# A change to a kernel

A Trainium2 kernel in Tile for eight cores. Each change is traced through the code before it is run; then its result is given, and at the end why.

## The inputs

From the reference program:

~~~python
kernel_name = 'mk_seq_postln_d1_jaxref_r8_8f351b'
~~~

The reference program's inputs, by name, type and shape, before any split over the cores:

~~~text
L0_attn_x: bfloat16 [8, 512, 128]
L0_attn_Wq: bfloat16 [128, 1024]
L0_attn_Wk: bfloat16 [128, 1024]
L0_attn_Wv: bfloat16 [128, 1024]
L0_attn_Wo: bfloat16 [1024, 128]
L0_attn_null_k: bfloat16 [1, 16, 1, 64]
L0_attn_null_v: bfloat16 [1, 16, 1, 64]
L0_attn_logit_scale: bfloat16 [16]
L0_ffn_wg: bfloat16 [32, 128]
L0_ffn_w1: bfloat16 [32, 128, 128]
L0_ffn_w2: bfloat16 [32, 128, 128]
L0_ffn_w3: bfloat16 [32, 128, 128]
L0_ffn_sw1: bfloat16 [128, 128]
L0_ffn_sw2: bfloat16 [128, 128]
L0_ffn_sw3: bfloat16 [128, 128]
~~~

## The kernel

This version passes the check below. Lines that stand in the diff are not repeated here, as marked.

~~~python
# ... lines 1 to 5 stand in the diff
BF16 = mybir.dt.bfloat16
ACT = mybir.ActivationFunctionType
ALU = mybir.AluOpType
AX = mybir.AxisListType
T, C, H, D = 512, 128, 16, 64
# ... lines 11 to 21 stand in the diff
    nc = tc.nc
    x_d = ins["L0_attn_x"]
    out_d = outs[0]
    with contextlib.ExitStack() as es:
        cp = es.enter_context(tc.sbuf_pool(name="const", bufs=1))
# ... lines 27 to 347 stand in the diff
~~~

## The check

Each version is built for the chip and then run in the instruction-level simulator with its race detector on. The run must end, and the outputs must be finite and agree with the reference within bounds. A version can fail by a data race, a semaphore race, a deadlock, NaN or inf, wrong values, a read of memory that it has not written, or a refusal by the build. The simulator fills memory that was never written with NaN and refuses most reads of bytes that still belong to an earlier tile. Tile gives a tile its slot at its first write; tiles of one tag take their slots in the order in which the code first writes them, while other ready work may be reordered; a deadlock over slots is found when the kernel is built.

## Change 1, to the kernel above

~~~diff
--- before.py
+++ after.py
@@ -1,5 +1,4 @@
 import contextlib
-import math
 import concourse.bass as bass
 from concourse import mybir
 F32 = mybir.dt.float32
@@ -11,11 +10,12 @@
 NT = 4
 E, K, G = 32, 4, 8
 CAP = 640
-SHIFT = 50.0
+SHIFT = 55.0
 EPS = 1e-5
-GROUPS = [list(range(0, 6)), list(range(6, 12)), list(range(12, 16))]
-OFF = [0, 512, 896, 1152]
 RG = [list(range(8))]
+OFFA = [0, 256]
+OFFB = [384, 640, 896, 1152]
+ORDER = ["A0", "B0", "A1", "B1", "A2", "A3", "B2", "A4", "A5", "B3", "A6", "A7", "B4", "B5", "B6", "B7"]
 def input_shard_spec():
     return {"L0_attn_x": (("core_a", "core_b", "hbm"), None, None)}
 def kernel(tc, ins, outs):
@@ -27,321 +27,439 @@
         wk = es.enter_context(tc.sbuf_pool(name="work", bufs=2))
         at_es = contextlib.ExitStack()
         at = at_es.enter_context(tc.sbuf_pool(name="att", bufs=1))
-        x_sb = cp.tile([128, NT, C], BF16, name="x_sb")
-        nc.sync.dma_start(out=x_sb[:], in_=x_d[0].rearrange("(i p) c -> p i c", p=128))
-        ls16 = cp.tile([128, H], BF16, name="ls16")
-        nc.scalar.dma_start(out=ls16[:], in_=ins["L0_attn_logit_scale"][:].unsqueeze(0).to_broadcast([128, H]))
+        pa = es.enter_context(tc.psum_pool(name="pa", bufs=2))
+        x_sb = at.tile([128, NT, C], BF16, name="x_sb")
         wq = at.tile([128, H, D], BF16, name="wq")
         wkk = at.tile([128, H * D], BF16, name="wkk")
         wv = at.tile([128, H * D], BF16, name="wv")
         wqf = wq[:].rearrange("p h d -> p (h d)")
-        nc.scalar.dma_start(out=wqf, in_=ins["L0_attn_Wq"][:, :])
-        nc.sync.dma_start(out=wkk[:], in_=ins["L0_attn_Wk"][:, :])
-        nc.sync.dma_start(out=wv[:], in_=ins["L0_attn_Wv"][:, :])
+        ls16 = at.tile([128, H], BF16, name="ls16")
         nkb = at.tile([128, H, D], BF16, name="nkb")
-        nc.scalar.dma_start(out=nkb[:], in_=ins["L0_attn_null_k"][0, :, 0, :].unsqueeze(0).to_broadcast([128, H, D]))
         nv_raw = at.tile([16, H, 65], BF16, name="nv_raw")
-        nc.vector.memset(nv_raw[:], 1.0)
-        nc.scalar.dma_start(out=nv_raw[:, :, 0:64],
-                            in_=ins["L0_attn_null_v"][0, :, 0, :].unsqueeze(0).to_broadcast([16, H, D]))
         wo = at.tile([128, 8, C], BF16, name="wo")
-        nc.scalar.dma_start(out=wo[:], in_=ins["L0_attn_Wo"].rearrange("(k p) c -> p k c", p=128))
-        wg_n = cp.tile([32, C], BF16, name="wg_n")
-        nc.scalar.dma_start(out=wg_n[:], in_=ins["L0_ffn_wg"][:, :])
+        wg_n = at.tile([32, C], BF16, name="wg_n")
         w1 = cp.tile([128, E + 1, 128], BF16, name="w1")
         w3 = cp.tile([128, E + 1, 128], BF16, name="w3")
         w2 = cp.tile([128, E + 1, 128], BF16, name="w2")
+        z1 = cp.tile([128, 1], F32, name="z1")
+        z2 = cp.tile([128, 1], F32, name="z2")
+        nc.vector.memset(z1[:], 0.0)
+        nc.sync.dma_start(out=x_sb[:], in_=x_d[0].rearrange("(i p) c -> p i c", p=128))
+        nc.scalar.dma_start(out=wqf[:, 0:256], in_=ins["L0_attn_Wq"][:, 0:256])
+        nc.sync.dma_start(out=wkk[:, 0:256], in_=ins["L0_attn_Wk"][:, 0:256])
+        nc.scalar.dma_start(out=ls16[:], in_=ins["L0_attn_logit_scale"][:].unsqueeze(0).to_broadcast([128, H]))
+        nc.sync.dma_start(out=wv[:], in_=ins["L0_attn_Wv"][:, :])
+        nc.scalar.dma_start(out=wqf[:, 256:1024], in_=ins["L0_attn_Wq"][:, 256:1024])
+        nc.sync.dma_start(out=wkk[:, 256:1024], in_=ins["L0_attn_Wk"][:, 256:1024])
+        nc.scalar.dma_start(out=nkb[:], in_=ins["L0_attn_null_k"][0, :, 0, :].unsqueeze(0).to_broadcast([128, H, D]))
+        nc.gpsimd.memset(nv_raw[:, :, 64:65], 1.0)
+        nc.sync.dma_start(out=nv_raw[:, :, 0:64],
+                          in_=ins["L0_attn_null_v"][0, :, 0, :].unsqueeze(0).to_broadcast([16, H, D]))
+        nc.scalar.activation(z2[:], z1[:], ACT.Exp)
+        nc.sync.dma_start(out=wo[:], in_=ins["L0_attn_Wo"].rearrange("(k p) c -> p k c", p=128))
+        nc.sync.dma_start(out=wg_n[:], in_=ins["L0_ffn_wg"][:, :])
+        for c0 in range(0, E, 8):
+            for (w, nm) in ((w1, "L0_ffn_w1"), (w3, "L0_ffn_w3")):
+                nc.sync.dma_start(out=w[:, c0:c0 + 8, :], in_=ins[nm][c0:c0 + 8].rearrange("e d h -> d e h"))
         for (w, sh) in ((w1, "L0_ffn_sw1"), (w3, "L0_ffn_sw3"), (w2, "L0_ffn_sw2")):
             nc.sync.dma_start(out=w[:, E, :], in_=ins[sh][:, :])
         for c0 in range(0, E, 8):
-            for (w, nm) in ((w1, "L0_ffn_w1"), (w3, "L0_ffn_w3"), (w2, "L0_ffn_w2")):
-                nc.sync.dma_start(out=w[:, c0:c0 + 8, :], in_=ins[nm][c0:c0 + 8].rearrange("e d h -> d e h"))
+            nc.sync.dma_start(out=w2[:, c0:c0 + 8, :], in_=ins["L0_ffn_w2"][c0:c0 + 8].rearrange("e d h -> d e h"))
         ones = cp.tile([128, 128], BF16, name="ones")
         nc.gpsimd.memset(ones[:], 1.0)
         ident = cp.tile([128, 128], BF16, name="ident")
         nc.gpsimd.affine_select(out=ident[:], in_=ones[:], compare_op=ALU.is_equal, fill=0.0, base=0,
                                 pattern=[[-1, 128]], channel_multiplier=1)
-        qs = cp.tile([128, 8], F32, name="qs")
-        lsv = ls16[:].rearrange("p (j two) -> p two j", two=2)
-        nc.gpsimd.tensor_copy(qs[0:64, :], lsv[0:64, 0, :])
-        nc.gpsimd.tensor_copy(qs[64:128, :], lsv[64:128, 1, :])
-        nc.scalar.activation(qs[:], qs[:], ACT.Exp)
-        qs16 = cp.tile([128, H], F32, name="qs16")
-        nc.scalar.activation(qs16[:], ls16[:], ACT.Exp)
-        wnp = at.tile([128, H, D], F32, name="wnp")
-        nc.gpsimd.tensor_tensor(wnp[:], wq[:], nkb[:], ALU.mult)
+        vaug = at.tile([128, NT, H, 65], BF16, name="vaug")
+        nc.vector.memset(vaug[:, :, :, 64:65], 1.0)
         nvbd = at.tile([128, H, 65], BF16, name="nvbd")
         nc.vector.memset(nvbd[:], 0.0)
         wnb = at.tile([128, 2, 128], BF16, name="wnb")
         nc.vector.memset(wnb[:], 0.0)
-        vaug = at.tile([128, NT, H, 65], BF16, name="vaug")
-        nc.vector.memset(vaug[:, :, :, 64:65], 1.0)
+        qs = at.tile([128, 8, 2], F32, name="qs")
+        qs16 = at.tile([128, H], F32, name="qs16")
+        nc.vector.memset(qs[:], 1.0)
+        nc.scalar.activation(qs16[:], ls16[:], ACT.Exp)
+        qv = qs16[:].rearrange("p (j two) -> p two j", two=2)
+        nc.vector.tensor_scalar(qs[0:64, :, 0], qv[0:64, 0, :], 0.125, None, ALU.mult)
+        nc.vector.tensor_scalar(qs[64:128, :, 0], qv[64:128, 1, :], 0.125, None, ALU.mult)
+        wnp = at.tile([128, H, D], F32, name="wnp")
+        nc.gpsimd.tensor_tensor(wnp[:], wq[:], nkb[:], ALU.mult)
+        nc.gpsimd.tensor_tensor(wnp[:, :, 0:32], wnp[:, :, 0:32], wnp[:, :, 32:64], ALU.add)
         nc.gpsimd.affine_select(out=nvbd[0:16], in_=nv_raw[:], compare_op=ALU.is_equal, fill=0.0, base=0,
                                 pattern=[[-1, H], [0, 65]], channel_multiplier=1)
         upper = cp.tile([128, 128], BF16, name="upper")
-        nc.gpsimd.affine_select(out=upper[:], in_=ones[:], compare_op=ALU.is_ge, fill=0.0, base=0,
-                                pattern=[[1, 128]], channel_multiplier=-1)
-        rt = cp.tile([128, 8, 8], F32, name="rt")
-        nc.gpsimd.memset(rt[:], 1.0)
-        nc.gpsimd.affine_select(out=rt[:], in_=rt[:], compare_op=ALU.is_gt, fill=0.0, base=0,
-                                pattern=[[1, 8], [-1, 8]], channel_multiplier=0)
+        identf = cp.tile([128, 128], F32, name="identf")
         half = cp.tile([128, 4], F32, name="half")
-        nc.gpsimd.memset(half[:], -0.5)
         epst = cp.tile([128, 1], F32, name="epst")
-        nc.gpsimd.memset(epst[:], EPS)
-        pid = nc.vector.partition_id()
+        rmask = cp.tile([128, 128], F32, name="rmask")
+        rt = cp.tile([128, 8], F32, name="rt")
+        def late_consts():
+            nc.gpsimd.affine_select(out=upper[:], in_=ones[:], compare_op=ALU.is_ge, fill=0.0, base=0,
+                                    pattern=[[1, 128]], channel_multiplier=-1)
+            nc.gpsimd.tensor_copy(identf[:], ident[:])
+            nc.gpsimd.memset(half[:], -0.5)
+            nc.gpsimd.memset(epst[:], EPS)
+            nc.gpsimd.memset(rt[:], 1.0 / 16.0)
+            nc.gpsimd.affine_select(out=rt[:], in_=rt[:], compare_op=ALU.is_gt, fill=0.0, base=0,
+                                    pattern=[[16, 8]], channel_multiplier=-1)
+            pid = nc.vector.partition_id()
+            nc.vector.tensor_copy(rmask[:], rt[:, bass.ds(pid, 1)].to_broadcast([128, 128]))
         xT = at.tile([128, T], BF16, name="xT")
-        qT = at.tile([128, 8, T], BF16, name="qT")
-        kT = at.tile([128, 8, T], BF16, name="kT")
+        qk = at.tile([128, 8, 2, T], BF16, name="qk")
         pT = at.tile([128, 8, 2, 1280], BF16, name="pT")
         pnull = at.tile([128, T], BF16, name="pnull")
-        rl = at.tile([128, NT, H], F32, name="rl")
-        yn = at.tile([128, NT, H, D], BF16, name="yn")
-        yT = at.tile([128, NT, 8, 128], BF16, name="yT")
+        rl = at.tile([128, 8, NT, 2], F32, name="rl")
+        yn = at.tile([128, 8, NT, 2, D], BF16, name="yn")
+        yT = at.tile([128, 8, T], BF16, name="yT")
         xr = at.tile([128, NT, C], F32, name="xr")
         x1 = at.tile([128, NT, C], F32, name="x1")
-        x1b = at.tile([128, NT, 2, C], BF16, name="x1b")
-        x1T = cp.tile([128, 2, T], BF16, name="x1T")
-        wgT = cp.tile([128, E], BF16, name="wgT")
-        with tc.psum_pool(name="pa", bufs=2) as pa:
-            ps = pa.tile([128, T], BF16, name="ps_xT", tag="y")
-            for i in range(NT):
-                nc.tensor.transpose(ps[:, i * 128:(i + 1) * 128], x_sb[:, i, :], ident[:])
-            nc.vector.tensor_copy(xT[:], ps[:])
-            def proj(p):
-                q = pa.tile([128, T], F32, name="pq", tag="pj")
-                nc.tensor.matmul(q[:], wqf[:, p * 128:(p + 1) * 128], xT[:], start=True, stop=True)
-                nc.vector.tensor_scalar(qT[:, p, :], q[:], qs[:, p:p + 1], 0.125, ALU.mult, ALU.mult)
-                k = pa.tile([128, T], F32, name="pk", tag="pj")
-                nc.tensor.matmul(k[:], wkk[:, p * 128:(p + 1) * 128], xT[:], start=True, stop=True)
-                nc.vector.tensor_copy(kT[:, p, :], k[:])
-            def vproj(i):
-                for hf in range(2):
-                    v = pa.tile([128, T], F32, name="pv", tag="pj")
-                    nc.tensor.matmul(v[:], xT[:, i * 128:(i + 1) * 128], wv[:, hf * 512:(hf + 1) * 512],
-                                     start=True, stop=True)
-                    nc.vector.tensor_copy(vaug[:, i, hf * 8:hf * 8 + 8, 0:64], v[:].rearrange("p (h d) -> p h d", d=64))
-            def scores(p):
-                for blk in ((0,), (1,), (2, 3)):
-                    sc = pa.tile([128, 2, T], F32, name="sc", tag="sc")
-                    o = 0
-                    for j in blk:
-                        n = T - 128 * j
-                        for hh in range(2):
-                            r = slice(64 * hh, 64 * hh + 64)
-                            nc.tensor.matmul(sc[:, hh, o:o + n], kT[r, p, j * 128:(j + 1) * 128], qT[r, p, j * 128:T],
-                                             start=True, stop=True)
-                        o += n
-                    nc.scalar.activation(pT[:, p, :, OFF[blk[0]]:OFF[blk[0]] + o], sc[:, :, 0:o], ACT.Exp, bias=-SHIFT)
-                    for j in blk:
-                        dv = pT[:, p, :, OFF[j]:OFF[j] + 128]
+        x1b = cp.tile([128, 2, T], BF16, name="x1b")
+        x1f = cp.tile([128, T], F32, name="x1f")
+        wgT = cp.tile([128, E], F32, name="wgT")
+        ps = pa.tile([128, T], BF16, name="ps_xT", tag="y")
+        for i in range(NT):
+            nc.tensor.transpose(ps[:, i * 128:(i + 1) * 128], x_sb[:, i, :], ident[:])
+        nc.vector.tensor_copy(xT[:], ps[:])
+        def proj(p):
+            q = pa.tile([128, 2, T], F32, name="pq", tag="pj", bufs=1)
+            nc.tensor.matmul(q[:, 0, :], wqf[:, p * 128:(p + 1) * 128], xT[:], start=True, stop=True)
+            nc.tensor.matmul(q[:, 1, :], wkk[:, p * 128:(p + 1) * 128], xT[:], start=True, stop=True)
+            nc.vector.tensor_tensor(qk[:, p, :, :], q[:], qs[:, p, :].unsqueeze(2).to_broadcast([128, 2, T]), ALU.mult)
+        def vproj(i, eng=None):
+            v = pa.tile([128, 2, T], F32, name="pv", tag="pj", bufs=1)
+            for hf in range(2):
+                nc.tensor.matmul(v[:, hf, :], xT[:, i * 128:(i + 1) * 128], wv[:, hf * 512:(hf + 1) * 512],
+                                 start=True, stop=True)
+            dst = vaug[:, i, :, 0:64]
+            src = v[:].rearrange("p f (h d) -> p (f h) d", d=64)
+            if eng == "act":
+                nc.scalar.copy(dst, src)
+            else:
+                nc.vector.tensor_copy(dst, src)
+        def scores(u):
+            p = int(u[1])
+            if u[0] == "A":
+                ops = [[(0, 0, 256, 0), (1, 128, 256, 256)]]
+            else:
+                ops = [[(0, 256, 512, 384), (1, 256, 512, 640)], [(2, 256, 512, 896), (3, 384, 512, 1152)]]
+            for blocks in ops:
+                sc = pa.tile([128, 2, T], F32, name="sc", tag="sc")
+                o = 0
+                for (j, t0, t1, off) in blocks:
+                    for hh in range(2):
+                        r = slice(64 * hh, 64 * hh + 64)
+                        nc.tensor.matmul(sc[:, hh, o:o + t1 - t0], qk[r, p, 1, j * 128:(j + 1) * 128], qk[r, p, 0, t0:t1],
+                                         start=True, stop=True)
+                    o += t1 - t0
+                off0 = blocks[0][3]
+                nc.scalar.activation(pT[:, p, :, off0:off0 + o], sc[:, :, 0:o], ACT.Exp, bias=-SHIFT)
+                for (j, t0, t1, off) in blocks:
+                    if t0 == j * 128:
+                        dv = pT[:, p, :, off:off + 128]
                         nc.gpsimd.affine_select(out=dv, in_=dv, compare_op=ALU.is_ge, fill=0.0, base=0,
                                                 pattern=[[0, 2], [1, 128]], channel_multiplier=-1)
-            def av(gi, i):
-                g = GROUPS[gi]
-                ng = len(g)
-                yp = pa.tile([128, 6, 65], F32, name="yp", tag="y")
-                for a, h in enumerate(g):
+        def blk(p, hh, j, i):
+            if i < 2:
+                o = OFFA[j] + (i * 128 - (0, 128)[j])
+            else:
+                o = OFFB[j] + (i * 128 - (256, 256, 256, 384)[j])
+            return pT[:, p, hh, o:o + 128]
+        def av(u):
+            p = int(u[1])
+            i0 = 0 if u[0] == "A" else 2
+            yp = pa.tile([128, 2, 2, 65], F32, name="yp", tag="y")
+            first = True
+            for ii in range(2):
+                i = i0 + ii
+                for hh in range(2):
                     for j in range(i + 1):
-                        o = OFF[j] + (i - j) * 128
-                        nc.tensor.matmul(yp[:, a, :], pT[:, h // 2, h % 2, o:o + 128], vaug[:, j, h, :],
-                                         start=(a == 0 and j == 0), stop=False, skip_group_check=True)
-                nc.tensor.matmul(yp[:, 0:ng, :], pnull[:, i * 128:(i + 1) * 128], nvbd[:, g[0]:g[0] + ng, :],
+                        nc.tensor.matmul(yp[:, ii, hh, :], blk(p, hh, j, i), vaug[:, j, 2 * p + hh, :],
+                                         start=first, stop=False, skip_group_check=True)
+                        first = False
+                nc.tensor.matmul(yp[:, ii, :, :], pnull[:, i * 128:(i + 1) * 128], nvbd[:, 2 * p:2 * p + 2, :],
                                  start=False, stop=True, skip_group_check=True)
-                r = rl[:, i, g[0]:g[0] + ng].unsqueeze(2)
-                nc.vector.reciprocal(r, yp[:, 0:ng, 64:65])
-                nc.vector.tensor_tensor(yn[:, i, g[0]:g[0] + ng, :], yp[:, 0:ng, 0:64], r.to_broadcast([128, ng, 64]), ALU.mult)
-            def null_key():
-                wn = at.tile([128, H], F32, name="wn")
-                nc.vector.reduce_sum(wn[:], wnp[:], axis=AX.X)
-                nc.vector.scalar_tensor_tensor(wn[:], wn[:], 0.125, qs16[:], ALU.mult, ALU.mult)
-                nc.vector.tensor_copy(wnb[:, 0, 0:H], wn[:])
-                nc.vector.tensor_tensor(wnb[:, 1, 0:H], wn[:], wnb[:, 0, 0:H], ALU.subtract)
-                np_ = pa.tile([128, T], F32, name="np_", tag="y")
-                for q in range(2):
-                    nc.tensor.matmul(np_[:], wnb[:, q, :], xT[:], start=(q == 0), stop=(q == 1))
-                nc.scalar.activation(pnull[:], np_[:], ACT.Exp, bias=-SHIFT)
-            proj(0)
-            proj(1)
+            r = rl[:, p, i0:i0 + 2, :].unsqueeze(3)
+            nc.vector.reciprocal(r, yp[:, :, :, 64:65])
+            nc.vector.tensor_tensor(yn[:, p, i0:i0 + 2, :, :], yp[:, :, :, 0:64], r.to_broadcast([128, 2, 2, 64]), ALU.mult)
+        def tr(u, eng="act"):
+            p = int(u[1])
+            i0 = 0 if u[0] == "A" else 2
+            tp = pa.tile([128, 2, 128], BF16, name="tp", tag="y")
+            for ii in range(2):
+                nc.tensor.transpose(tp[:, ii, :], yn[:, p, i0 + ii, :, :], ident[:])
+            dst = yT[:, p, i0 * 128:(i0 + 2) * 128]
+            src = tp[:].rearrange("p a b -> p (a b)")
+            if eng == "act":
+                nc.scalar.copy(dst, src)
+            else:
+                nc.vector.tensor_copy(dst, src)
+        def wo_mm(ao, hf, p, first):
+            for ii in range(2):
+                i = 2 * hf + ii
+                nc.tensor.matmul(ao[:, ii, :], yT[:, p, i * 128:(i + 1) * 128], wo[:, p, :],
+                                 start=(first and ii == 0), stop=(p == 7), skip_group_check=True)
+        def ln1(hf, ao):
+            s2 = slice(2 * hf, 2 * hf + 2)
+            nc.vector.tensor_tensor(xr[:, s2, :], ao, x_sb[:, s2, :], ALU.add)
+            st = wk.tile([128, 2, 6], F32, name="st", tag="st")
+            mv = wk.tile([128, 2, 2], F32, name="mv", tag="mv")
+            rs = wk.tile([128, 2], F32, name="rs", tag="rs")
+            for ii in range(2):
+                nc.vector.bn_stats(st[:, ii, :], xr[:, 2 * hf + ii, :])
+            for ii in range(2):
+                nc.vector.bn_aggr(mv[:, ii, :], st[:, ii, :])
+            nc.vector.tensor_scalar(rs[:], mv[:, :, 1], EPS, None, ALU.add)
+            nc.gpsimd.tensor_tensor(rs[:], rs[:], half[:, 0:2], ALU.pow)
+            for ii in range(2):
+                nc.vector.tensor_scalar(x1[:, 2 * hf + ii, :], xr[:, 2 * hf + ii, :], mv[:, ii, 0:1], rs[:, ii:ii + 1],
+                                        ALU.subtract, ALU.mult)
+            xp = pa.tile([128, 2, 128], F32, name="xp", tag="y")
+            for ii in range(2):
+                nc.tensor.transpose(xp[:, ii, :], x1[:, 2 * hf + ii, :], identf[:])
+            hs = slice(hf * 256, hf * 256 + 256)
+            xpf = xp[:].rearrange("p a b -> p (a b)")
+            nc.scalar.copy(x1b[:, 0, hs], xpf)
+            nc.vector.tensor_copy(x1f[:, hs], xpf)
+            nc.gpsimd.tensor_tensor(x1b[:, 1, hs], x1f[:, hs], x1b[:, 0, hs], ALU.subtract)
+        def null_key():
+            wn = at.tile([128, H], F32, name="wn")
+            nc.vector.reduce_sum(wn[:], wnp[:, :, 0:32], axis=AX.X)
+            nc.vector.scalar_tensor_tensor(wn[:], wn[:], 0.125, qs16[:], ALU.mult, ALU.mult)
+            nc.vector.tensor_copy(wnb[:, 0, 0:H], wn[:])
+            nc.vector.tensor_tensor(wnb[:, 1, 0:H], wn[:], wnb[:, 0, 0:H], ALU.subtract)
+            np_ = pa.tile([128, T], F32, name="np_", tag="y")
+            for q in range(2):
+                nc.tensor.matmul(np_[:], wnb[:, q, :], xT[:], start=(q == 0), stop=(q == 1))
+            nc.scalar.activation(pnull[:], np_[:], ACT.Exp, bias=-SHIFT)
+        proj(0)
+        ao_b = None
+        pend_y, pend_x = [], []
+        nproj, nv = 1, 0
+        for n, u in enumerate(ORDER):
+            scores(u)
+            while nproj < 8 and any(int(w[1]) >= nproj for w in ORDER[n + 1:n + 3]):
+                proj(nproj)
+                nproj += 1
+            if n in (0, 1, 3, 5):
+                vproj(nv, "act" if n < 1 else None)
+                nv += 1
+            if n == 2:
+                null_key()
+            if n == 4:
+                late_consts()
+            pend_y.append(u)
+            if n >= 3:
+                for _ in range(2 if len(pend_y) > 3 else 1):
+                    w = pend_y.pop(0)
+                    for w2_ in pend_x:
+                        tr(w2_)
+                    pend_x = [w]
+                    av(w)
+            if n == 13:
+                wps = pa.tile([128, E], BF16, name="wps", tag="y")
+                nc.tensor.transpose(wps[:], wg_n[:], ident[0:32, 0:32])
+                nc.vector.tensor_copy(wgT[:], wps[:])
+                ao_a = pa.tile([128, 2, C], F32, name="ao_a", tag="y")
+                for p in range(8):
+                    wo_mm(ao_a, 0, p, p == 0)
+                ln1(0, ao_a[:])
+        assert nproj == 8 and nv == 4
+        ao_b = pa.tile([128, 2, T], F32, name="ao_b", tag="pj", bufs=1)
+        aob = ao_b[:, 0, 0:256].rearrange("p (a c) -> p a c", a=2)
+        with tc.high_priority():
+            while pend_y:
+                w = pend_y.pop(0)
+                for w2_ in pend_x:
+                    tr(w2_)
+                pend_x = [w]
+                av(w)
+            for w2_ in pend_x:
+                tr(w2_)
             for p in range(8):
-                scores(p)
-                if p + 2 < 8:
-                    proj(p + 2)
-                if p < 4:
-                    vproj(p)
-                if p == 2:
-                    null_key()
-                if p == 3:
-                    av(0, 0)
-                    av(0, 1)
-                if p == 4:
-                    av(0, 2)
-                    av(0, 3)
-                if p == 6:
-                    av(1, 0)
-                    av(1, 1)
-                if p == 7:
-                    av(1, 2)
-                    av(1, 3)
-            wps = pa.tile([128, E], BF16, name="wps", tag="pj")
-            nc.tensor.transpose(wps[:], wg_n[:], ident[0:32, 0:32])
-            nc.vector.tensor_copy(wgT[:], wps[:])
-            for i in range(NT):
-                av(2, i)
-                tp = pa.tile([128, 8, 128], BF16, name="tp", tag="sc")
-                for kk in range(8):
-                    nc.tensor.transpose(tp[:, kk, :], yn[:, i, 2 * kk:2 * kk + 2, :], ident[:])
-                nc.scalar.copy(yT[:, i, :, :], tp[:])
-                ao = pa.tile([128, C], F32, name="ao", tag="pj")
-                for kk in range(8):
-                    nc.tensor.matmul(ao[:], yT[:, i, kk, :], wo[:, kk, :], start=(kk == 0), stop=(kk == 7))
-                nc.vector.tensor_tensor(xr[:, i, :], ao[:], x_sb[:, i, :], ALU.add)
-                st = wk.tile([128, 6], F32, name="st", tag="st")
-                mv = wk.tile([128, 2], F32, name="mv", tag="mv")
-                rs = wk.tile([128, 1], F32, name="rs", tag="rs")
-                nc.vector.bn_stats(st[:], xr[:, i, :])
-                nc.vector.bn_aggr(mv[:], st[:])
-                nc.vector.tensor_scalar(rs[:], mv[:, 1:2], EPS, None, ALU.add)
-                nc.gpsimd.tensor_tensor(rs[:], rs[:], half[:, 0:1], ALU.pow)
-                nc.vector.tensor_scalar(x1[:, i, :], xr[:, i, :], mv[:, 0:1], rs[:], ALU.subtract, ALU.mult)
-                nc.scalar.copy(x1b[:, i, 0, :], x1[:, i, :])
-                nc.vector.tensor_tensor(x1b[:, i, 1, :], x1[:, i, :], x1b[:, i, 0, :], ALU.subtract)
-                xp = pa.tile([128, 2, 128], BF16, name="xp", tag="pj")
-                for q in range(2):
-                    nc.tensor.transpose(xp[:, q, :], x1b[:, i, q, :], ident[:])
-                nc.scalar.copy(x1T[:, :, i * 128:(i + 1) * 128], xp[:])
+                wo_mm(aob, 1, p, p == 0)
+            ln1(1, aob)
+        gm = cp.tile([128, NT, G], F32, name="gm")
+        gs = cp.tile([128, NT, 8], F32, name="gs")
+        pen = cp.tile([128, NT, G], F32, name="pen")
+        ex = cp.tile([128, NT, E], F32, name="ex")
+        ex2 = cp.tile([128, NT, E], F32, name="ex2")
+        mk = cp.tile([128, NT, E], F32, name="mk")
+        ms = cp.tile([128, NT, 8], F32, name="ms")
+        sel = cp.tile([128, NT, E], BF16, name="sel")
+        zz = cp.tile([128, NT], F32, name="zz")
+        gt = cp.tile([128, NT, E], F32, name="gt")
+        s4 = cp.tile([128, NT], F32, name="s4")
+        nm = cp.tile([128, NT], F32, name="nm")
+        lgs = {}
+        def gate_sel(hf):
+            s2 = slice(2 * hf, 2 * hf + 2)
+            lg = pa.tile([128, 2, E], F32, name="lg_ps", tag="y")
+            for ii in range(2):
+                i = 2 * hf + ii
+                nc.tensor.matmul(lg[:, ii, :], x1f[:, i * 128:(i + 1) * 128], wgT[:], start=True, stop=True)
+            nc.vector.tensor_reduce(gm[:, s2, :], lg[:].rearrange("p i (g m) -> p i g m", m=4), AX.X, ALU.max)
+            for ii in range(2):
+                nc.vector.max(gs[:, 2 * hf + ii, :], gm[:, 2 * hf + ii, :])
+            for ii in range(2):
+                i = 2 * hf + ii
+                nc.vector.tensor_scalar(pen[:, i, :], gm[:, i, :], gs[:, i, 3:4], -1e30, ALU.is_lt, ALU.mult)
+            nc.vector.tensor_tensor(mk[:, s2, :].rearrange("p i (g m) -> p (i g) m", m=4),
+                                    lg[:].rearrange("p i (g m) -> p (i g) m", m=4),
+                                    pen[:, s2, :].rearrange("p i g -> p (i g)").unsqueeze(2).to_broadcast([128, 2 * G, 4]), ALU.add)
+            for ii in range(2):
+                nc.vector.max(ms[:, 2 * hf + ii, :], mk[:, 2 * hf + ii, :])
+            nc.vector.tensor_tensor(sel[:, s2, :], mk[:, s2, :], ms[:, s2, 3:4].to_broadcast([128, 2, E]), ALU.is_ge)
+            nc.vector.tensor_tensor(ex[:, s2, :], lg[:], gs[:, s2, 0:1].to_broadcast([128, 2, E]), ALU.subtract)
+        def gate_w(hf):
+            s2 = slice(2 * hf, 2 * hf + 2)
+            nc.scalar.activation(ex[:, s2, :], ex[:, s2, :], ACT.Tanh, scale=0.5)
+            nc.vector.tensor_scalar(ex2[:, s2, :], ex[:, s2, :], -1.0, 1.0, ALU.mult, ALU.add)
+            nc.vector.scalar_tensor_tensor(ex[:, s2, :], ex[:, s2, :], 1.0, ex2[:, s2, :], ALU.add, ALU.divide)
+            nc.vector.reduce_sum(zz[:, s2], ex[:, s2, :], axis=AX.X)
+            nc.vector.tensor_tensor(gt[:, s2, :], ex[:, s2, :], sel[:, s2, :], ALU.mult)
+            nc.vector.reduce_sum(s4[:, s2], gt[:, s2, :], axis=AX.X)
+            nc.vector.scalar_tensor_tensor(s4[:, s2], zz[:, s2], 1e-9, s4[:, s2], ALU.mult, ALU.add)
+            nc.vector.reciprocal(s4[:, s2], s4[:, s2])
+            nc.vector.tensor_tensor(gt[:, s2, :], gt[:, s2, :], s4[:, s2].unsqueeze(2).to_broadcast([128, 2, E]), ALU.mult)
         at_es.close()
         mo = es.enter_context(tc.sbuf_pool(name="moe", bufs=1, reuse_waits="tile"))
         gall = mo.tile([128, E, T], BF16, name="gall")
         gdr = nc.dram_tensor("gate_rows", [E, T], BF16)
         mine = [mo.tile([128, 2 * C], BF16, name=f"mine{q}") for q in range(2)]
         every = [mo.tile([128, 8, 2 * C], BF16, name=f"every{q}") for q in range(2)]
-        with tc.psum_pool(name="pb", bufs=1, reuse_waits="tile") as pb, tc.sbuf_pool(name="ub", bufs=4, reuse_waits="tile") as ub:
-            hps = {}
-            us = {}
-            order = [E] + list(range(E))
-            def up(n):
-                e = order[n]
-                hp = pb.tile([128, 2, T], F32, name="hp", tag="hp", bufs=3)
-                nc.tensor.matmul(hp[:, 0, :], w1[:, e, :], x1T[:, 0, :], start=True, stop=True)
-                nc.tensor.matmul(hp[:, 1, :], w3[:, e, :], x1T[:, 0, :], start=True, stop=True)
-                s = ub.tile([128, T], BF16, name="s", tag="s", bufs=4)
-                nc.scalar.activation(s[:], hp[:, 0, :], ACT.Silu)
-                u = ub.tile([128, T], BF16, name="u", tag="u", bufs=22)
+        ub = es.enter_context(tc.sbuf_pool(name="ub", bufs=4, reuse_waits="tile"))
+        us = {}
+        ntile = [0]
+        def hp_tile():
+            n = ntile[0] % 3
+            ntile[0] += 1
+            if n == 2:
+                return pa.tile([128, 2, T], F32, name="hpj", tag="pj", bufs=1)
+            return pa.tile([128, 2, T], F32, name="hsc", tag="sc")
+        def parts(un):
+            kind, c = un
+            if kind == "S":
+                return [(E, 0, 512, 0)]
+            t0 = 0 if kind == "A" else 256
+            return [(2 * c, t0, 256, 0), (2 * c + 1, t0, 256, 256)]
+        def up(un, pool_u=False):
+            hp = hp_tile()
+            for w_, (q, w) in enumerate(((0, w1), (1, w3))):
+                for (e, t0, n, o) in parts(un):
+                    nc.tensor.matmul(hp[:, q, o:o + n], w[:, e, :], x1b[:, 0, t0:t0 + n], start=True, stop=True)
+            s = ub.tile([128, T], BF16, name="s", tag="s", bufs=4)
+            nc.scalar.activation(s[:], hp[:, 0, :], ACT.Silu)
+            u = ub.tile([128, T], BF16, name="u", tag="u", bufs=26)
+            if pool_u:
+                h3 = ub.tile([128, T], BF16, name="h3", tag="h3", bufs=3)
+                nc.scalar.copy(h3[:], hp[:, 1, :])
+                nc.gpsimd.tensor_tensor(u[:], s[:], h3[:], ALU.mult)
+            else:
                 nc.vector.tensor_tensor(u[:], s[:], hp[:, 1, :], ALU.mult)
-                us[n] = u
-            def gate():
-                lg = pb.tile([128, NT, E], F32, name="lg_ps", tag="hp", bufs=3)
-                for i in range(NT):
-                    for q in range(2):
-                        nc.tensor.matmul(lg[:, i, :], x1T[:, q, i * 128:(i + 1) * 128], wgT[:], start=(q == 0), stop=(q == 1))
-                gm = cp.tile([128, NT, G], F32, name="gm")
-                nc.vector.tensor_reduce(gm[:], lg[:].rearrange("p i (g m) -> p i g m", m=4), AX.X, ALU.max)
-                gs = cp.tile([128, NT, 8], F32, name="gs")
-                for i in range(NT):
-                    nc.vector.max(gs[:, i, :], gm[:, i, :])
-                pen = cp.tile([128, NT, G], F32, name="pen")
-                nc.vector.tensor_tensor(pen[:], gm[:], gs[:, :, 3:4].to_broadcast([128, NT, G]), ALU.is_ge)
-                ex = cp.tile([128, NT, E], F32, name="ex")
-                nc.vector.tensor_tensor(ex[:], lg[:], gs[:, :, 0:1].to_broadcast([128, NT, E]), ALU.subtract)
-                nc.scalar.activation(ex[:], ex[:], ACT.Exp)
-                nc.vector.tensor_scalar(pen[:], pen[:], 1.0, 1e30, ALU.subtract, ALU.mult)
-                mk = cp.tile([128, NT, E], F32, name="mk")
-                nc.vector.tensor_tensor(mk[:].rearrange("p i (g m) -> p (i g) m", m=4), lg[:].rearrange("p i (g m) -> p (i g) m", m=4),
-                                        pen[:].rearrange("p i g -> p (i g)").unsqueeze(2).to_broadcast([128, NT * G, 4]), ALU.add)
-                ms = cp.tile([128, NT, 8], F32, name="ms")
-                for i in range(NT):
-                    nc.vector.max(ms[:, i, :], mk[:, i, :])
-                sel = cp.tile([128, NT, E], BF16, name="sel")
-                nc.vector.tensor_tensor(sel[:], mk[:], ms[:, :, 3:4].to_broadcast([128, NT, E]), ALU.is_ge)
-                cnt_ps = pb.tile([128, E], F32, name="cnt_ps", tag="sm")
-                for i in range(NT):
-                    nc.tensor.matmul(cnt_ps[:], ones[:], sel[:, i, :], start=(i == 0), stop=(i == 3))
-                cnt = cp.tile([128, E], F32, name="cnt")
-                nc.vector.tensor_copy(cnt[:], cnt_ps[:])
-                allc = cp.tile([128, 8, E], F32, name="allc")
-                with tc.collective(replica_groups=RG, shared_outs=[allc[:]], sems=1) as cc:
-                    inc = cc.remote_dma_broadcast_einops(allc[:], cnt[:], remote_sem=cc.sems[0], repeat="R p f -> S p R f")
-                    cc.wait_inc(cc.sems[0], inc, acquire=[allc[:]])
-                zz = cp.tile([128, NT], F32, name="zz")
-                nc.vector.reduce_sum(zz[:], ex[:], axis=AX.X)
-                gt = cp.tile([128, NT, E], F32, name="gt")
-                nc.vector.tensor_tensor(gt[:], ex[:], sel[:], ALU.mult)
-                s4 = cp.tile([128, NT], F32, name="s4")
-                nc.vector.reduce_sum(s4[:], gt[:], axis=AX.X)
-                nc.vector.scalar_tensor_tensor(s4[:], zz[:], 1e-9, s4[:], ALU.mult, ALU.add)
-                nc.vector.reciprocal(s4[:], s4[:])
-                nc.vector.tensor_tensor(gt[:], gt[:], s4[:].unsqueeze(2).to_broadcast([128, NT, E]), ALU.mult)
-                cum = pb.tile([128, NT, E], F32, name="cum", tag="sm")
-                for i in range(NT):
-                    nc.tensor.matmul(cum[:, i, :], upper[:], sel[:, i, :], start=True, stop=(i == 0))
-                    for q in range(i):
-                        nc.tensor.matmul(cum[:, i, :], ones[:], sel[:, q, :], start=False, stop=(q == i - 1))
-                tmp = cp.tile([128, 8, E], F32, name="tmp")
-                nc.vector.tensor_tensor(tmp[:], allc[:],
-                                        rt[:, bass.ds(pid, 1), :].rearrange("p o r -> p (o r)").unsqueeze(2).to_broadcast([128, 8, E]), ALU.mult)
-                base = cp.tile([128, E], F32, name="base")
-                nc.vector.reduce_sum(base[:], tmp[:].rearrange("p r e -> p e r"), axis=AX.X)
-                nc.vector.tensor_scalar(base[:], base[:], -1.0, float(CAP), ALU.mult, ALU.add)
-                kp = cp.tile([128, NT, E], F32, name="kp")
-                nc.vector.tensor_tensor(kp[:], cum[:], base[:].unsqueeze(1).to_broadcast([128, NT, E]), ALU.is_le)
-                gb = cp.tile([128, NT, E], BF16, name="gb")
-                nc.vector.tensor_tensor(gb[:], gt[:], kp[:], ALU.mult)
-                gT_ps = pb.tile([32, T], BF16, name="gT_ps", tag="sm")
-                for i in range(NT):
-                    nc.tensor.transpose(gT_ps[:, i * 128:(i + 1) * 128], gb[:, i, :], ident[:])
-                gT = cp.tile([32, T], BF16, name="gT")
-                nc.vector.tensor_copy(gT[:], gT_ps[:])
-                nc.sync.dma_start(out=gdr[:, :], in_=gT[:])
-                for c0 in range(0, E, 4):
-                    nc.sync.dma_start(out=gall[:, c0:c0 + 4, :], in_=gdr[c0:c0 + 4, :].unsqueeze(0).to_broadcast([128, 4, T]))
-            gate()
-            yacc = pb.tile([128, NT, C], F32, name="yacc")
-            x1v = x1T[:].rearrange("c q (p i) -> c q i p", i=4)
+            us[un] = u
+        with tc.high_priority():
+            gate_sel(0)
+            gate_sel(1)
+            cnt_ps = pa.tile([16, E], F32, name="cnt_ps", tag="y")
             for i in range(NT):
-                for q in range(2):
-                    nc.tensor.matmul(yacc[:, i, :], x1v[:, q, i, :], ident[:], start=(i == 0 and q == 0), stop=False,
-                                     skip_group_check=True)
-            def down(n):
-                e = order[n]
-                u = us.pop(n)
-                if e < E:
-                    v = ub.tile([128, T], BF16, name="v", tag="v", bufs=6)
-                    eng = nc.vector if n % 5 in (1, 3) else nc.gpsimd
-                    eng.tensor_tensor(v[:], u[:], gall[:, e, :], ALU.mult)
-                else:
-                    v = u
-                vv = v[:].rearrange("h (p i) -> h i p", i=4)
-                for i in range(NT):
-                    nc.tensor.matmul(yacc[:, i, :], vv[:, i, :], w2[:, e, :], start=False, stop=(n == E), skip_group_check=True)
-            dn = 0
-            LAG0 = 17
-            for n in range(E + 1):
-                up(n)
-                if n >= LAG0:
-                    for _ in range(2):
-                        if dn < n - 1:
-                            down(dn)
-                            dn += 1
-            while dn <= E:
-                down(dn)
-                dn += 1
-            st2 = cp.tile([128, NT, 6], F32, name="st2")
-            mv2 = cp.tile([128, NT, 2], F32, name="mv2")
-            rs2 = cp.tile([128, NT], F32, name="rs2")
+                nc.tensor.matmul(cnt_ps[:], ones[:, 0:16], sel[:, i, :], start=(i == 0), stop=(i == 3))
+            cnt = cp.tile([128, E], F32, name="cnt")
+            nc.vector.tensor_copy(cnt[0:16, :], cnt_ps[:])
+            allc = cp.tile([128, E], F32, name="allc")
+            with tc.collective(replica_groups=RG, shared_outs=[allc[:]], sems=1) as cc:
+                inc = cc.remote_dma_broadcast_einops(allc[:], cnt[0:16, :], remote_sem=cc.sems[0], repeat="R p f -> S (R p) f")
+                cc.wait_inc(cc.sems[0], inc, acquire=[allc[:]])
+            gate_w(0)
+            gate_w(1)
+            cum = pa.tile([128, NT, E], F32, name="cum", tag="y")
             for i in range(NT):
+                nc.tensor.matmul(cum[:, i, :], upper[:], sel[:, i, :], start=(i == 0), stop=False, skip_group_check=True)
+                for q in range(i):
+                    nc.tensor.matmul(cum[:, i, :], ones[:], sel[:, q, :], start=False, stop=False, skip_group_check=True)
+            nc.tensor.matmul(cum[:], rmask[:], allc[:].unsqueeze(1).to_broadcast([128, NT, E]), start=False, stop=True,
+                             skip_group_check=True)
+            gb = cp.tile([128, NT, E], BF16, name="gb")
+            nc.vector.scalar_tensor_tensor(gb[:], cum[:], float(CAP), gt[:], ALU.is_le, ALU.mult)
+            gT_ps = pa.tile([32, T], BF16, name="gT_ps", tag="y")
+            for i in range(NT):
+                nc.tensor.transpose(gT_ps[:, i * 128:(i + 1) * 128], gb[:, i, :], ident[:])
+            gT = cp.tile([32, T], BF16, name="gT")
+            nc.vector.tensor_copy(gT[:], gT_ps[:])
+            nc.sync.dma_start(out=gdr[:, :], in_=gT[:])
+            for hs in (slice(0, 256), slice(256, 512)):
+                for c0 in range(0, E, 8):
+                    nc.sync.dma_start(out=gall[:, c0:c0 + 8, hs],
+                                      in_=gdr[c0:c0 + 8, hs].unsqueeze(0).to_broadcast([128, 8, 256]))
+        units = [("A", c) for c in range(16)] + [("S", 0)] + [("B", c) for c in range(16)]
+        yacc = None
+        dcount = [0]
+        def down(un, pool_v):
+            u = us.pop(un)
+            kind, c = un
+            if kind == "S":
+                v = u
+            else:
+                v = ub.tile([128, T], BF16, name="v", tag="v", bufs=6)
+                t0 = 0 if kind == "A" else 256
+                eng = nc.gpsimd if pool_v else nc.vector
+                eng.tensor_tensor(v[:].rearrange("p (q t) -> p q t", q=2), u[:].rearrange("p (q t) -> p q t", q=2),
+                                  gall[:, 2 * c:2 * c + 2, t0:t0 + 256], ALU.mult)
+            last = un == ("A", 15) or un == ("B", 15)
+            for (e, t0, n, o) in parts(un):
+                for h0 in range(n // 256):
+                    hf = t0 // 256 + h0
+                    vv = v[:, o + h0 * 256:o + h0 * 256 + 256].rearrange("h (p i) -> h i p", i=2)
+                    for ii in range(2):
+                        nc.tensor.matmul(yacc[:, 2 * hf + ii, :], vv[:, ii, :], w2[:, e, :], start=False,
+                                         stop=(last and e % 2 == 1), skip_group_check=True)
+        ov = out_d.rearrange("r (h p i) c -> h p r (i c)", h=2, i=2)
+        st2 = cp.tile([128, NT, 6], F32, name="st2")
+        mv2 = cp.tile([128, NT, 2], F32, name="mv2")
+        rs2 = cp.tile([128, NT], F32, name="rs2")
+        def ln2(hf):
+            s2 = slice(2 * hf, 2 * hf + 2)
+            for i in (2 * hf, 2 * hf + 1):
                 nc.vector.bn_stats(st2[:, i, :], yacc[:, i, :])
+            for i in (2 * hf, 2 * hf + 1):
                 nc.vector.bn_aggr(mv2[:, i, :], st2[:, i, :])
-            nc.scalar.activation(rs2[:], mv2[:, :, 1], ACT.Sqrt, bias=epst[:])
-            nc.vector.reciprocal(rs2[:], rs2[:])
-            for i in range(NT):
-                nc.vector.tensor_scalar(mine[i // 2][:, (i % 2) * C:(i % 2 + 1) * C], yacc[:, i, :], mv2[:, i, 0:1], rs2[:, i:i + 1],
+            if hf == 0:
+                nc.vector.tensor_scalar(rs2[:, s2], mv2[:, s2, 1], EPS, None, ALU.add)
+                nc.gpsimd.tensor_tensor(rs2[:, s2], rs2[:, s2], half[:, 0:2], ALU.pow)
+            else:
+                nc.scalar.activation(rs2[:, s2], mv2[:, s2, 1], ACT.Sqrt, bias=epst[:])
+                nc.vector.reciprocal(rs2[:, s2], rs2[:, s2])
+            for i in (2 * hf, 2 * hf + 1):
+                nc.vector.tensor_scalar(mine[hf][:, (i % 2) * C:(i % 2 + 1) * C], yacc[:, i, :], mv2[:, i, 0:1], rs2[:, i:i + 1],
                                         ALU.subtract, ALU.mult)
-        ov = out_d.rearrange("r (p i) c -> p r (i c)", i=4)
-        with tc.collective(replica_groups=RG, shared_outs=[every[0][:], every[1][:]], sems=2) as cc:
-            incs = [cc.remote_dma_broadcast_einops(every[q][:], mine[q][:], remote_sem=cc.sems[q], repeat="R p f -> S p R f")
-                    for q in range(2)]
-            for q in range(2):
-                cc.wait_inc(cc.sems[q], incs[q], acquire=[every[q][:]])
-        for q in range(2):
-            (nc.sync if q == 0 else nc.scalar).dma_start(out=ov[:, :, q * 256:(q + 1) * 256], in_=every[q][:])
+            with tc.collective(replica_groups=RG, shared_outs=[every[hf][:]], sems=1) as cc:
+                inc = cc.remote_dma_broadcast_einops(every[hf][:], mine[hf][:], remote_sem=cc.sems[0], repeat="R p f -> S p R f")
+                cc.wait_inc(cc.sems[0], inc, acquire=[every[hf][:]])
+            nc.sync.dma_start(out=ov[hf], in_=every[hf][:])
+        LAG = 18
+        POOL_U = {0, 2, 4, 6, 8, 10}
+        dn = 0
+        for n, un in enumerate(units):
+            up(un, n in POOL_U)
+            if n == 12:
+                yacc = pa.tile([128, NT, C], F32, name="yacc", tag="y")
+                for hf in range(2):
+                    xv = x1b[:, :, hf * 256:hf * 256 + 256].rearrange("c q (p i) -> c q i p", i=2)
+                    for ii in range(2):
+                        for q in range(2):
+                            nc.tensor.matmul(yacc[:, 2 * hf + ii, :], xv[:, q, ii, :], ident[:],
+                                             start=(hf == 0 and ii == 0 and q == 0), stop=False, skip_group_check=True)
+                order_d = [("S", 0)] + [("A", c) for c in range(16)] + [("B", c) for c in range(16)]
+            if n >= LAG:
+                for _ in range(2):
+                    if dn < len(order_d) and order_d[dn] in us:
+                        down(order_d[dn], dn % 5 in (0, 2))
+                        dn += 1
+                        if dn == 17:
+                            ln2(0)
+        while dn < len(order_d):
+            down(order_d[dn], dn % 5 in (0, 2))
+            dn += 1
+            if dn == 17:
+                ln2(0)
+        ln2(1)
~~~

### Trace

1. Hunks in order.
   - Header: `SHIFT` goes from 50 to 55. `GROUPS` and `OFF` give way to `OFFA`, `OFFB` and `ORDER`.
   - Loads: `x_sb`, `ls16` and `wg_n` move into pool `att`. Wq and Wk load in two pieces, and the expert weights in another order.
   - Constants: `qs` becomes [128,8,2]. `identf`, `rmask` and `late_consts()` are new, and `rt` becomes [128,8].
   - PSUM: one pool `pa` for the whole kernel, with tags "y" (2 slots), "sc" (2) and "pj" (1).
   - Attention: units "A" (query tiles 0,1) and "B" (2,3) per head pair. `av` and `tr` run on lagging lists `pend_y` and `pend_x`.
   - Gate: split by half. `cnt` shrinks to 16 partitions, `allc` to [128,E], and `cum` takes the remote counts through `rmask`.
   - Experts: units of two experts on half the tokens, with hp tiles in "sc" and "pj" and `yacc` in "y". There is one output collective per half.

2. PSUM space. "sc" is [128,2,512] F32, 4096 bytes or 2 banks, times 2 slots: 4 banks. "pj" is 2 banks in one slot. "y" tiles are at most 2048 bytes, 2 slots: 2 banks. The sum is 8 of 8 banks, and the old `pb` pool is gone. It fits exactly.

3. Score layout. For "A", block (0,0,256) goes to 0 and (1,128,256) to 256, 384 columns in all, matching `OFFA = [0, 256]`. For "B", the first op fills 384..895 and the second 896..1279, with j=3 at 1152. In `blk` for i=3, j=3: 1152 + (384-384) = 1152; for i=2, j=1: 640 + 0. The tile width of 1280 is met. The diagonal mask runs where `t0 == j*128`: j=0 and 1 in A, j=2 and 3 in B. The layout is consistent.

4. Are q and k ready for `scores`? `proj(0)` precedes the loop. After n=0, `ORDER[1:3]` is B0, A1, so proj(1) runs; A1 is at n=2. After n=2, `ORDER[3:5]` is B1, A2, so proj(2) runs, ahead of n=4. `qs` has column 1 at 1.0 from the memset, and column 0 is scaled for each 64-partition half. The reads have their writers.

5. `vproj` runs at n=0, 1, 3, 5 for tiles 0..3. The first `av` is at n=3. It pops two units because `len(pend_y)` is 4: A0, then B0. `av("B0")` takes j up to 3, so it reads `vaug[:, 2]` and `vaug[:, 3]`. At n=3, `vproj(nv)` has written tile 2 only; tile 3 is written at n=5. Question: does that read precede its write in program order?

6. The pop count has to be rechecked. `pend_y` receives A0, B0, A1, B1 at n=0..3, and pops happen only for `n >= 3`. At n=3 the length is 4 when `range(2 if len(pend_y) > 3 else 1)` is evaluated, so the body runs twice: `av("A0")`, then `tr("A0")` and `av("B0")`. In `av("B0")`, ii=1 gives i=3 and `for j in range(i + 1)` reaches j=3, with operand `vaug[:, 3, 0, :]` and then `vaug[:, 3, 1, :]`. Columns 0..63 of tile 3 are written only by `vproj(3)`, called when n is 5. The early `nc.vector.memset(vaug[:, :, :, 64:65], 1.0)` covers column 64 alone. Tile turns program order into dependencies, so the later vproj becomes a write after this read, and nothing makes the matmul wait for it. The read meets bytes never written.

7. Could those bytes hold something harmless? `vaug` sits in `att`, bufs=1, and got its slot at the column-64 memset; no printed line reuses space before it. The bytes are the NaN fill. A zeroed probability would not mask it either, since zero times NaN is NaN; besides, the diagonal block (3,3) has nonzero entries. The finding stands on every schedule.

8. The same counting for `tr` and `wo_mm`. After n=3 the list is [A1, B1], so from n=4 each trip pops `ORDER[n-2]`. At n=13 the pop is `ORDER[11]` = A7: `tr("A6")` runs, `pend_x = [A7]`, `av("A7")` runs. Then `if n == 13` runs `wo_mm(ao_a, 0, p, ...)` for p=0..7. For p=7 it reads `yT[:, 7, 0:256]`, whose only writer is `tr("A7")`, called at n=14. This is a second read before the write, equally certain, and it reaches `ln1(0)`.

9. `null_key` runs at n=2, before the first `pnull` read at n=3. `late_consts` runs at n=4, before `half` and `identf` are read at n=13. `nv_raw` has its last column set by GpSimd and the rest by DMA before the `nvbd` select.

10. PSUM flags in `av`: only the first matmul has `start=True`. The Trainium skill's PSUM page says a first-flagged matmul clears the bits over its whole bank and quadrants, and later ones overwrite where the bit is clear. The four column groups of `yp` therefore each start clean. `wo_mm` starts only at p=0, ii=0, and `cum` only at i=0; both follow the same rule.

11. Counts: `cnt_ps` is 16 equal rows; `allc` has 8×16 = 128 rows. `rt` keeps 1/16 where 16r - p > 0, which is ranks below r. The sum over 16 rows restores the count. The compare `is_le` against 640 matches the old base subtraction.

12. Slots later: `ao_b` takes "pj" after proj(7) and the last vproj; `yacc` takes one "y" and no later "y" tile is asked for. No cycle is visible. GpSimd operands `s`, `h3`, `u` and `gall` are all SBUF.

13. Weighing. Two reads come before their only writer: `vaug[:, 3]` in `av("B0")` at n=3, met first, and `yT[:, 7, 0:256]` at n=13. Both are certain, and no build rule seen printed stops them earlier. The forecast is a read of unwritten memory, whose NaN fill would otherwise spread through `yp` to the output; the neighbouring possibility is that it is reported as NaN.

Verdict before the run: it reads memory that it has not written, or goes out of bounds (chance of passing: 3 in 100).

### Result

The version read memory that it had not written, or went out of bounds.

~~~text
concourse.bass_interp.WorkerFailure: Worker process crashed during simulation: 1 (exit code 1), 2 (exit code 1), 3 (exit code 1), 4 (exit code 1), 5 (exit code 1), 6 (exit code 1), 7 (exit code 1), 8 (exit code 1)
Worker 1 raised RuntimeError: Attempt to read data for sbuf tensor vaug_153 (id: 22) accessed memory that's partially uninitialized
(The other workers' errors are in this exception's `raised`, and on stderr.)
~~~

## Trying a fix

Steps 5 to 7 found this fault: `vaug_153` (id 22), refused on all 8 workers, is the `vaug` that `av("B0")` reads. Step 8's `yT` read is the same slip. Each writer must precede its reader, so `vproj` moves earlier and the `n == 13` block later.

~~~diff
--- before.py
+++ after.py
@@ -242,5 +242,5 @@
                 proj(nproj)
                 nproj += 1
-            if n in (0, 1, 3, 5):
+            if n in (0, 1, 2, 3):
                 vproj(nv, "act" if n < 1 else None)
                 nv += 1
@@ -257,5 +257,5 @@
                     pend_x = [w]
                     av(w)
-            if n == 13:
+            if n == 14:
                 wps = pa.tile([128, E], BF16, name="wps", tag="y")
                 nc.tensor.transpose(wps[:], wg_n[:], ident[0:32, 0:32])
~~~

`vproj(3)` now runs at n=3, ahead of both pops, and `nv` still ends at 4. At n=14 the pop runs `tr("A7")` before `wo_mm` reads pair 7. No tile is added; the order over the one "pj" slot and the two "y" slots changes, yet each tile is drained without a later one. The larger risk is hidden behind: the `(R p)` broadcast into `allc` and the split output collectives have not yet run. Chance of passing: 75 in 100.

The patched version stopped with an error in the simulator.

~~~text
concourse.bass_interp.WorkerFailure: Worker process crashed during simulation: 1 (exit code 1), 2 (exit code 1), 3 (exit code 1), 4 (exit code 1), 5 (exit code 1), 6 (exit code 1), 7 (exit code 1), 8 (exit code 1)
Worker 1 raised NotImplementedError: DVE TensorScalarPtr out=[dt.float32@ex_815_set:[[128, 128], [1, 64]]] in=[dt.float32@ex_815_set:[[128, 128], [1, 64]], 1, dt.float32@ex2_816_set:[[128, 128], [1, 64]]] op0=AluOpType.add reverse0=False op1=AluOpType.divide reverse1=False apply_transpose=False is_tensor_scalar_addr=False is_scalar_tensor_tensor=True is_tensor_tensor_scan=False negate_second_output=False  update:S[DVE_88]++1 layer=timed_kernel: divide has no VectorE implementation on trn2 (neuron-cc rejects it); use GpSimd
(The other workers' errors are in this exception's `raised`, and on stderr.)
~~~

### A second try, on top of the first

The first fault is gone and another one that it hid now shows: `vaug` is no longer named, and the run reaches the gate. The message names a VectorE instruction with float32 output and first input `ex_815_set`, scalar 1, second input `ex2_816_set`, op0 add and op1 divide. That is `nc.vector.scalar_tensor_tensor(ex[:, s2, :], ex[:, s2, :], 1.0, ex2[:, s2, :], ALU.add, ALU.divide)` in `gate_w`, which change 1 added to form exp from tanh as (1 + t) / (1 - t). The 64 columns are two token tiles of 32 experts. Divide has no VectorE form on trn2. A repair has to supply the same quotient: `nc.vector.reciprocal` on `ex2`, then a multiply, both already used here on VectorE. Moving the two-operation instruction to GpSimd would rest on a form printed nowhere. No other printed line uses `ALU.divide`.

~~~diff
--- before.py
+++ after.py
@@ -316,5 +316,6 @@
             nc.scalar.activation(ex[:, s2, :], ex[:, s2, :], ACT.Tanh, scale=0.5)
             nc.vector.tensor_scalar(ex2[:, s2, :], ex[:, s2, :], -1.0, 1.0, ALU.mult, ALU.add)
-            nc.vector.scalar_tensor_tensor(ex[:, s2, :], ex[:, s2, :], 1.0, ex2[:, s2, :], ALU.add, ALU.divide)
+            nc.vector.reciprocal(ex2[:, s2, :], ex2[:, s2, :])
+            nc.vector.scalar_tensor_tensor(ex[:, s2, :], ex[:, s2, :], 1.0, ex2[:, s2, :], ALU.add, ALU.mult)
             nc.vector.reduce_sum(zz[:, s2], ex[:, s2, :], axis=AX.X)
             nc.vector.tensor_tensor(gt[:, s2, :], ex[:, s2, :], sel[:, s2, :], ALU.mult)
~~~

The logit minus its row maximum is at most 0, so `ex2` lies between 1 and 2 and its reciprocal is finite; the product equals the quotient up to rounding, far below the bf16 of `gb`. No tile or slot is added. What remains is what the stop may have hidden: the `(R p)` broadcast, the `rmask` matmul, the expert units and the two output collectives. Recounted, their layouts agree, so a pass is the likelier outcome. Chance of passing: 77 in 100.

The patched version passed the check.

The run confirms that the three edits together pass; the n=14 hunk was never tested alone, and the patched version was not run on a chip. The patch cures the faults. It gives up projecting tiles 2 and 3 later, although tile 2 at n=3 was already in time, and it gives up starting half A's output projection at n=13. Delaying B0's pop until after `vproj(3)` is another possible repair, which was not run. The first cause's "refused on all 8 workers" is unproven: all 8 crashed, but only Worker 1's error is printed.

## Why change 1 failed

Program order decides the case: Tile builds dependencies from accesses in the order the code makes them, so a later projection has to wait for an earlier read and cannot supply it. Before the change, `vproj(p)` ran for p=0 to 3 and `av(0, 0)` came only after `vproj(3)`, in trip 3. The transposes into `yT` stood directly before the `Wo` matmuls of the same tile.

The refusal is the simulator's rule, shown by the message. A chip would be harmed too, by the code's own order: the matmul would use whatever bytes lay there as V (not run).

The second fault has its own rule, which the second message states: divide has no VectorE implementation on trn2, and neuron-cc rejects it. The kernel before the change took exp directly with `ACT.Exp` at the gate and had no divide there.

The trace in hindsight. The forecast was right. Step 6 decided it, by recounting the pops at n=3 and setting them against the `vproj` trips. A false detail: step 13 says both reads come before "their only writer", but `vaug[:, 3]` has two writers, the column-64 memset and `vproj(3)`; step 6 had this right. Step 1's "`cnt` shrinks to 16 partitions" is inexact: the tile stays [128, E], and only its first 16 partitions are written and sent.

The result settles step 5's question. It does not test step 8's second fault, which the code bears out: the patched version moves that block to n=14, but no run had the block at n=13 with the first fault gone. The trace missed the `ALU.divide` in `gate_w`, which the first try's run exposed. Steps 2 and 12, on space and slots, are borne out by the pass of the patched version, whose tiles and slot counts are the same.

To carry over. When a software-pipelined loop is re-ordered by trip-number conditions and a pending list, tabulate for each trip which tiles are written and which the popped unit reads, counting double pops. A producer that the code issues after a reader, in the same trip or a later one, cannot feed that reader. Check each new operation against the engine it is issued on as well, since an early stop hides later faults.
